# A change to a kernel

A Trainium2 kernel in raw Bass. Each change is traced through the code before it is run; then its result is given, and at the end why.

## The inputs

From the reference program:

~~~python
kernel_name = 'mk_sandwich_d2_jaxref_r8_494bf6'
~~~

The reference program's inputs, by name, type and shape:

~~~text
L0_attn_video: float32 [8, 512, 128]
L0_attn_Wq: float32 [128, 128]
L0_attn_bq: float32 [128]
L0_attn_Wk: float32 [128, 128]
L0_attn_bk: float32 [128]
L0_attn_Wv: float32 [128, 128]
L0_attn_bv: float32 [128]
L0_attn_Wo: float32 [128, 128]
L0_attn_bo: float32 [128]
L0_attn_proj: float32 [32, 8]
L0_attn_W1: float32 [512, 128]
L0_attn_b1: float32 [512]
L0_attn_W2: float32 [128, 512]
L0_attn_b2: float32 [128]
L0_attn_g2: float32 [128]
L0_attn_be2: float32 [128]
L0_attn_g3: float32 [128]
L0_attn_be3: float32 [128]
L0_ffn_in_proj_w: float32 [384, 128]
L0_ffn_in_proj_b: float32 [384]
L0_ffn_out_proj_w: float32 [128, 128]
L0_ffn_out_proj_b: float32 [128]
L0_ffn_gate_w: float32 [8, 128]
L0_ffn_gate_b: float32 [8]
L0_ffn_expert_w: float32 [8, 128, 128]
L0_ffn_expert_b: float32 [8, 128]
L0_ffn_ln1_w: float32 [128]
L0_ffn_ln1_b: float32 [128]
L0_ffn_ln2_w: float32 [128]
L0_ffn_ln2_b: float32 [128]
L1_attn_Wq: float32 [128, 128]
L1_attn_Wk: float32 [128, 128]
L1_attn_Wv: float32 [128, 128]
L1_attn_Wo: float32 [128, 128]
L1_attn_We: float32 [16, 128]
L1_ffn_gate_W: float32 [8, 128]
L1_ffn_w1_e: float32 [8, 128, 512]
L1_ffn_w3_e: float32 [8, 128, 512]
L1_ffn_w2_e: float32 [8, 512, 128]
L1_ffn_w1_s: float32 [8, 128, 64]
L1_ffn_w3_s: float32 [8, 128, 64]
L1_ffn_w2_s: float32 [8, 64, 128]
~~~

## The kernel

This version passes the check below. Parts that the changes do not touch are left out, as marked.

~~~python
from contextlib import ExitStack
import concourse.bass as bass
from concourse import mybir
F32 = mybir.dt.float32
F32R = mybir.dt.float32r
BF16 = mybir.dt.bfloat16
I32, U32 = mybir.dt.int32, mybir.dt.uint32
ALU = mybir.AluOpType
ACT = mybir.ActivationFunctionType
AXX = mybir.AxisListType.X
RMAX = bass.bass_isa.ReduceOp.max
B, S, D = 8, 512, 128
P = 128
T = S // P
H, DH = 16, 8
# ... lines 16 to 18 left out
NE = 8
LANES = 2
WIDE = 4
EPS = 1e-5
EPS_K = 1e-4
SCALE = DH ** -0.5
PADS = (NE * B * S + S) // S
class Chain:
    def __init__(self, eng, sem, per, passed):
        self.eng, self.sem, self.per, self.passed = eng, sem, per, passed
        self.b, self.n, self.base = 0, 0, 0
    def start(self, b, base=0):
        self.b, self.n, self.base = b, 0, base
    def do(self, ins):
        self.n += 1
        return ins.then_inc(self.sem, 1)
    def sync(self, but=0):
        self.eng.wait_ge(self.sem, self.b * self.per + (self.base + self.n - but))
    def end(self):
        assert self.n == self.per, f"the chain signals {self.n} times an iteration"
def bc(ap, n):
    return ap.unsqueeze(1).broadcast_to([ap.shape[0], n, ap.shape[1]])
def each(ap, n):
    return ap.unsqueeze(len(ap.shape)).broadcast_to(list(ap.shape) + [n])
def ln_stats(nc, ch, src, stats, mv):
    for t in range(T):
        ch.do(nc.vector.bn_stats(stats[:, t, :], src[:, t, :]))
    ch.sync()
    ch.eng.sem_inc(ch.passed, 1)
    for t in range(T):
        ch.do(nc.vector.bn_aggr(mv[:, t, :], stats[:, t, :]))
    ch.sync()
    return nc.vector.tensor_scalar_add(mv[:, :, 1], mv[:, :, 1], EPS)
def wide_stats(nc, ch, src, stats, mv):
    n = len(src)
    for L in range(n + 1):
# ... lines 55 to 64 left out
def ln_apply(nc, ch, dst, src, mv, rstd):
    for t in range(T):
        ch.do(nc.vector.tensor_scalar(dst[:, t, :], src[:, t, :], mv[:, t, 0:1], rstd[:, t:t + 1],
                                      ALU.subtract, ALU.mult))
# ... lines 69 to 77 left out
        def _(pool):
            numbers = sorted(sem.num for sem in sems)
            start = 0
            for n in range(1, len(numbers) + 1):
                if n == len(numbers) or numbers[n] != numbers[n - 1] + 1:
                    pool.sem_clear(range(numbers[start], numbers[n - 1] + 1))
                    start = n
def performer_layer(nc, X, ident, w, consts, padded):
    ctx = ExitStack()
    with ctx:
        sems = []
        def sem(name):
            sems.append(ctx.enter_context(nc.semaphore("pf_" + name)))
            return sems[-1]
        sb = lambda name, shape, dt=F32: ctx.enter_context(nc.sbuf_tensor("pf_" + name, shape, dt))
        sb2 = lambda name, shape, dt=F32: [sb(f"{name}{L}", shape, dt) for L in range(LANES)]
        sem2 = lambda name: [sem(f"{name}{L}") for L in range(LANES)]
# ... lines 95 to 105 left out
        ones = sb("ones", [P, 32])
        half = sb("half", [P, T])
        stats, mv, rstd = sb2("stats", [P, T, 6]), sb2("mv", [P, T, 2]), sb2("rstd", [P, T])
        y, yb, yT = sb2("y", [P, T, D]), sb2("yb", [P, T, D]), sb2("yT", [P, S])
# ... lines 110 to 121 left out
        loaded, projected, init, half_ready = sem("loaded"), sem("projected"), sem("init"), sem("half_ready")
        passed = sem("passed")
        var_ready, rstd_ready = sem2("var_ready"), sem2("rstd_ready")
        y_ready, yb_ready, yT_ps, yT_ready = sem2("y_ready"), sem2("yb_ready"), sem2("yT_ps"), sem2("yT_ready")
# ... lines 126 to 135 left out
        dve_steps, r_ready = sem2("dve_steps"), sem2("r_ready")
        PER = 4 * 3 * T - 1 + 2 * 2 + 6
        first_loads = [(wq, w["WqT"]), (wk, w["WkT"]), (wv, w["WvT"]), (bq, w["bq"]), (bk, w["bk"]),
                       (hsel, consts["hsel"]), (bv, w["bv"])]
        loads = [(bo, w["bo"]), (bmask, consts["bmask"]), (wo, w["WoT"]), (g2, w["g2"]), (be2, w["be2"]),
                 (w1, w["W1T"]), (b1, w["b1"]), (w2, w["W2T"]), (b2, w["b2"]), (g3, w["g3"]), (be3, w["be3"])]
        lanes = range(LANES)
# ... lines 143 to 152 left out
        block = ctx.enter_context(nc.Block())
# ... lines 154 to 172 left out
            def rsqrt(L, norm):
                pool.wait_ge(var_ready[L], norm + 1)
                nc.gpsimd.tensor_tensor(rstd[L][:], mv[L][:, :, 1], half[:], ALU.pow).then_inc(rstd_ready[L], 1)
# ... lines 176 to 210 left out
            def moments(L, src):
                ln_stats(nc, ch[L], src, stats[L], mv[L]).then_inc(var_ready[L], 1)
# ... lines 213 to 235 left out
                def affine(L, tile, gain, shift):
                    ch[L].do(nc.vector.tensor_tensor(tile[:], tile[:], bc(gain[:], T), ALU.mult))
                    ch[L].sync()
                    return nc.vector.tensor_tensor(tile[:], tile[:], bc(shift[:], T), ALU.add)
# ... lines 240 to 491 left out
GH = 4
NG = H // GH
CE = D // 8
HIGH, LOW = (1, 2), (0, 3)
def attention_layer(nc, X, Y, ident, w, consts, causal):
    layer = "rope_" if causal else "ctx_"
    halves = nc.dram_tensor(layer + "halves", [B, 6, D, S], F32, kind="Internal").ap()
    contexts = None if causal else nc.dram_tensor(layer + "contexts", [B, 6, CE, S], F32, kind="Internal").ap()
    guards = nc.dram_tensor(layer + "guards", [NG, P, 32], F32, kind="Internal").ap()
    KS = 96
# ... lines 502 to 508 left out
    if causal:
        STATS, AGGR, EPS_STEP, OFFSETS, NORM = 0, 1, 2, 4, 5
        AT = {"yT": 8, "rT": 12, "q": 14, "k": 15, "v": 17, "o0": 2, "o1": 10, "oT": 18, "wo": 22}
    else:
        STATS, AGGR, EPS_STEP, OFFSETS, NORM = 0, 1, 2, 4, 5
        AT = {"yT": 8, "q": 12, "k": 13, "c": 15, "v": 18, "o0": 2, "o1": 10, "oT": 17, "wo": 21}
    TURN = 6
    STATS2 = 23
    AGGR2, EPS2, OFFSETS2, NORM2 = STATS2 + 1, STATS2 + 2, STATS2 + 4, STATS2 + 6
    ctx = ExitStack()
    with ctx:
        sb = lambda name, shape, dt=F32: ctx.enter_context(nc.sbuf_tensor(layer + name, shape, dt))
        sems = []
        def sem(name):
            sems.append(ctx.enter_context(nc.semaphore(layer + name)))
            return sems[-1]
# ... lines 525 to 548 left out
        loads = [(wq, w["WqT"]), (wk, w["WkT"]), (wv, w["WvT"])]
        out_loads = [(wo, w["WoT"])]
        yT, qk, qk4 = sb("yT", [P, S]), sb("qk", [P, 2, S]), sb("qk4", [P, 4, S], F32R)
        stats, mv, rstd, nb = sb("stats", [P, T, 6]), sb("mv", [P, B, T, 2]), sb("rstd", [P, B, T]), sb("nb", [P, B, T])
        half = sb("half", [P, T])
# ... lines 554 to 559 left out
            turned, rot, rT, yb = sb("turned", [P, T, D]), sb("rot", [P, T, D]), sb("rT", [P, S]), sb("yb", [P, T, D])
            tokens = lambda c: Y[:, c * T:(c + 1) * T, :]
        else:
            we, cc, c4, y = sb("we", [P, CE]), sb("cc", [CE, 2, S]), sb("c4", [CE, 4, S], F32R), sb("y", [P, T, D])
# ... lines 564 to 567 left out
        stats2, mv2, rstd2, nb2 = sb("stats2", [P, T, 6]), sb("mv2", [P, T, 2]), sb("rstd2", [P, T]), sb("nb2", [P, T])
        loaded, out_loaded, k_clear, half_ready = sem("loaded"), sem("out_loaded"), sem("k_clear"), sem("half_ready")
# ... lines 570 to 575 left out
        dve_steps, pool_steps = sem("dve_steps"), sem("pool_steps")
        var_ready, rstd_ready, nb_ready, y_ready, turned_ready, rot_ready = sem("var_ready"), sem("rstd_ready"), sem("nb_ready"), sem("y_ready"), sem("turned_ready"), sem("rot_ready")
        yT_ps, yT_ready, rT_ps, rT_ready = sem("yT_ps"), sem("yT_ready"), sem("rT_ps"), sem("rT_ready")
# ... lines 579 to 582 left out
        var2_ready, rstd2_ready, nb2_ready, z_ready, done = sem("var2_ready"), sem("rstd2_ready"), sem("nb2_ready"), sem("z_ready"), sem("done")
        def group(b, g):
            return b + g // NG, g % NG
        within = lambda b: 0 <= b < B
        tile = lambda ap, t: ap[:, t * P:(t + 1) * P]
        by_token = lambda bank: bank[:].rearrange("p (t d) -> p t d", t=T)
        rounds = range(-2, B + 1)
        ring, side = [], []
# ... lines 591 to 601 left out
        def bank(name, b, k=0):
            return side_bank[0] if SIDE and name != "s" else s_bank[spot[name, b, k] % SR]
        ctx.callback(clear, nc, sems)
        block = ctx.enter_context(nc.Block())
# ... lines 606 to 672 left out
            def inverse_root(c):
                pool.wait_ge(var_ready, c + 1)
                nc.gpsimd.tensor_tensor(rstd[:, c], mv[:, c, :, 1], half[:], ALU.pow).then_inc(rstd_ready, 1)
            def inverse_root2(a):
                pool.wait_ge(var2_ready, a + 1)
                nc.gpsimd.tensor_tensor(rstd2[:], mv2[:, :, 1], half[:], ALU.pow).then_inc(rstd2_ready, 1)
# ... lines 679 to 805 left out
            def offsets(c):
                dve.wait_ge(rstd_ready, c + 1)
                nc.vector.scalar_tensor_tensor(nb[:, c], mv[:, c, :, 0], -1.0, rstd[:, c], ALU.mult, ALU.mult).then_inc(nb_ready, 1)
# ... lines 809 to 857 left out
            def offsets2(a):
                dve.wait_ge(rstd2_ready, a + 1)
                nc.vector.scalar_tensor_tensor(nb2[:], mv2[:, :, 0], -1.0, rstd2[:], ALU.mult, ALU.mult).then_inc(nb2_ready, 1)
# ... lines 861 to 928 left out
            def normalise(c):
                act.wait_ge(nb_ready, c + 1)
                if c and not causal:
                    act.wait_ge(yT_ps, c)
                for t in range(T):
                    last = nc.scalar.activation(tokens(c)[:, t, :], X[:, c * T + t, :], ACT.Identity, scale=rstd[:, c, t:t + 1],
                                                bias=nb[:, c, t:t + 1])
                last.then_inc(y_ready, 1)
            def keep_turned(c):
                act.wait_ge(yT_ps, c + 1)
                nc.scalar.activation(yT[:], bank("yT", c)[:], ACT.Copy).then_inc(yT_ready, 1)
# ... lines 940 to 963 left out
            def exponentials(b, n, u):
                if n % GH == 0 and u == 0 and b * NG + n // GH >= 2:
                    act.wait_ge(pv_done, (b * NG + n // GH - 1) * T)
                act.wait_ge(st_ready, (b * H + n) * 2 + u + 1)
                nc.scalar.activation(probs[n // GH % 2][:, n % GH, u * units[0]:u * units[0] + units[u]],
                                     st_bank[u][:, 0:units[u]], ACT.Exp, scale=SCALE if causal else 1.0).then_inc(p_ready, 1)
# ... lines 970 to 985 left out
            def normalise2(a):
                act.wait_ge(nb2_ready, a + 1)
                if a:
                    act.wait_ge(done, a)
                for t in range(T):
                    last = nc.scalar.activation(z[:, t, :], r[:, t, :], ACT.Identity, scale=rstd2[:, t:t + 1], bias=nb2[:, t:t + 1])
                last.then_inc(z_ready, 1)
# ... lines 993 to 1059 left out
                    last = nc.tensor.transpose(tile(bank("yT", c), t), tokens(c)[:, t, :], ident[:])
# ... lines 1061 to 1194 left out
    left = probs if k == 0 else tmp
# ... lines 1196 to 1213 left out
def gate_tokens(nc, SRC, ident, w, consts, GATES, prefix, experts=None, halves=None, values=None):
    ctx = ExitStack()
    with ctx:
        sb = lambda name, shape, dt=F32: ctx.enter_context(nc.sbuf_tensor(prefix + name, shape, dt))
        sems = []
        lanes = range(WIDE)
        IT = B // WIDE
        def sem(name):
            sems.append(ctx.enter_context(nc.semaphore(prefix + name)))
            return sems[-1]
        sb2 = lambda name, shape, dt=F32: [sb(f"{name}{L}", shape, dt) for L in lanes]
        sem2 = lambda name: [sem(f"{name}{L}") for L in lanes]
        y_bank = [ctx.enter_context(nc.psum_tensor(f"{prefix}y_bank{L}", [P, 512], F32)) for L in lanes]
        small = [ctx.enter_context(nc.psum_tensor(f"{prefix}small{L}", [P, 512], F32)) for L in lanes]
        gw, order = sb("gw", [P, NE]), sb("order", [P, NE])
        loads = [(gw, w["gateT"]), (order, consts["order"])]
        FIRST = 2
        if halves is None:
            gb, eb = sb("gb", [P, NE]), sb("eb", [NE, D])
# ... lines 1233 to 1238 left out
        stats, mv, rstd = sb2("stats", [P, T, 6]), sb2("mv", [P, T, 2]), sb2("rstd", [P, T])
        half = sb("half", [P, T])
        if halves is None:
            lg, tmp = sb("lg", [P, B * T, NE]), sb("tmp", [P, B * T, NE])
            hot, red = sb("hot", [P, 2, B * T, NE]), sb("red", [P, B * T, 2])
        loaded, half_ready, passed, dve_steps = sem("loaded"), sem("half_ready"), sem("passed"), sem("dve_steps")
        staged = [sem(f"staged{k}") for k in range(2)]
        high_ready, low_ready = sem("high_ready"), sem("low_ready")
        var_ready, rstd_ready, y_ready = sem2("var_ready"), sem2("rstd_ready"), sem2("y_ready")
        yT_ps, yf_ready, yT_kept, gate_ps = sem2("yT_ps"), sem2("yf_ready"), sem2("yT_kept"), sem2("gate_ps")
        lg_ready, e_ready, gates_ready = sem("lg_ready"), sem("e_ready"), sem("gates_ready")
        gl_ready, gT_ps, gT_ready, bias_ps, biased = sem2("gl_ready"), sem2("gT_ps"), sem2("gT_ready"), sem2("bias_ps"), sem2("biased")
        PER = (WIDE * (3 * T - 1) + WIDE if halves else 0) + WIDE
        ctx.callback(clear, nc, sems)
        block = ctx.enter_context(nc.Block())
        @block.sync
        def _(sp):
            for dst, src in loads:
                sp.dma_start(dst[:], src).then_inc(loaded, 16)
            def stage_in(e, k):
                sp.dma_start(stage[k][:, 0, :], w["w1"][e]).then_inc(staged[k], 16)
                sp.dma_start(stage[k][:, 1, :], w["w3"][e]).then_inc(staged[k], 16)
                sp.dma_start(stage[k][:, 2, :], w["w2"][e].rearrange("p c d -> p (c d)")).then_inc(staged[k], 16)
            if halves:
                for e in range(FIRST):
                    stage_in(e, e)
        @block.gpsimd
        def _(pool):
            nc.gpsimd.memset(half[:], -0.5).then_inc(half_ready, 1)
            pool.wait_ge(half_ready, 1)
            if halves:
                with pool.Fori(0, IT) as i:
                    for L in lanes:
                        pool.wait_ge(var_ready[L], i + 1)
                        nc.gpsimd.tensor_tensor(rstd[L][:], mv[L][:, :, 1], half[:], ALU.pow).then_inc(rstd_ready[L], 1)
# ... lines 1274 to 1294 left out
        def _(dve):
            ch = Chain(dve, dve_steps, PER, passed)
            with dve.Fori(0, IT) as i:
                ch.start(i)
                tiles = [bass.ds((i * WIDE + L) * T, T) for L in lanes]
                if halves:
                    for L, last in enumerate(wide_stats(nc, ch, [SRC[:, tiles[L], :] for L in lanes], stats, mv)):
                        last.then_inc(var_ready[L], 1)
                    for L in lanes:
                        x = SRC[:, tiles[L], :]
                        dve.wait_ge(rstd_ready[L], i + 1)
# ... lines 1306 to 1310 left out
                        last.then_inc(y_ready[L], 1)
# ... lines 1312 to 1315 left out
                else:
                    for L in lanes:
                        nc.vector.tensor_copy(y[L][:], SRC[:, tiles[L], :]).then_inc(y_ready[L], 1)
                dve.wait_ge(loaded, 16 * len(loads))
                for L in lanes:
                    dve.wait_ge(gate_ps[L], i + 1)
                    logits = small[L][:, 0:T * NE].rearrange("p (t e) -> p t e", e=NE)
# ... lines 1323 to 1328 left out
            if halves:
                for e in range(FIRST):
                    dve.wait_ge(high_ready, e + 1)
                    nc.vector.tensor_tensor(low[:, e], stage[e][:], high[:, e].bitcast(F32), ALU.subtract).then_inc(low_ready, 1)
            else:
                ch.start(0, IT * PER)
                ch.sync()
                shift_logits(nc, ch, lg, red).then_inc(lg_ready, 1)
# ... lines 1337 to 1340 left out
                keep_chosen(nc, ch, lg, hot, GATES).then_inc(gates_ready, 1)
                dve.wait_ge(gates_ready, 1)
                with dve.Fori(0, IT) as i:
                    for L in lanes:
                        nc.vector.tensor_copy(gl[L][:], GATES[:, bass.ds((i * WIDE + L) * T, T), :]).then_inc(gl_ready[L], 1)
                    for L in lanes:
                        own = SRC[:, bass.ds((i * WIDE + L) * T, T), :]
                        dve.wait_ge(bias_ps[L], i + 1)
                        nc.vector.tensor_tensor(own, y_bank[L][:].rearrange("p (t d) -> p t d", t=T), own, ALU.add).then_inc(biased[L], 1)
        @block.tensor
        def _(pe):
            with pe.Fori(0, IT) as i:
                for L in lanes:
                    pe.wait_ge(y_ready[L], i + 1)
# ... lines 1355 to 1357 left out
                pe.wait_ge(loaded, 16 * len(loads))
# ... lines 1359 to 1366 left out
            if not halves:
                pe.wait_ge(lg_ready, 1)
                with pe.Fori(0, IT) as i:
                    for L in lanes:
                        pe.wait_ge(gl_ready[L], i + 1)
                        for t in range(T):
                            last = nc.tensor.transpose(small[L][0:NE, t * P:(t + 1) * P], gl[L][:, t, :], ident[:])
                        last.then_inc(gT_ps[L], 1)
                    for L in lanes:
                        pe.wait_ge(gT_ready[L], i + 1)
                        for t in range(T):
                            last = nc.tensor.matmul(y_bank[L][:, t * P:(t + 1) * P], gT[L][:, t * P:(t + 1) * P], eb[:],
                                                    start=True, stop=True)
# ... lines 1380 to 1512 stand in the diff
    G, GN = 2, B * T // 2
    DX = D + 2
    XR, YR, RING, LAG, WR = 5, 3, 4, 3, 3
    TILES = [("shared", b) for b in range(FRONT)] + [("routed", j) for j in range(NT)] + [("shared", b) for b in range(FRONT, B)]
    N = len(TILES)
    LOADS = [None] + list(range(NT)) + ([None] if FRONT < B else [])
    uses = [0 if k == "shared" and n < FRONT else n + 1 if k == "routed" else NT + 1 for k, n in TILES]
    last_use = {s: max(i for i in range(N) if uses[i] == s) for s in range(len(LOADS))}
    routed_before = lambda i: sum(1 for k, _ in TILES[:i] if k == "routed")
    M = N * FC
    ctx = ExitStack()
    with ctx:
        sems = []
        def sem(name):
            sems.append(ctx.enter_context(nc.semaphore("sw_" + name)))
            return sems[-1]
        sb = lambda name, shape, dt=F32: ctx.enter_context(nc.sbuf_tensor("sw_" + name, shape, dt))
        ps = lambda name: ctx.enter_context(nc.psum_tensor("sw_" + name, [P, 512], F32))
        xs, ys = consts["xs"], nc.dram_tensor("sw_ys", [2 * B * S, D], F32, kind="Internal").ap()
# ... lines 1532 to 1534 left out
        logits = d_bank
        gw, order, tables, marks = sb("gw", [P, NE]), sb("order", [P, NE]), sb("tables", [P, 3, P]), sb("marks", [P, NE + 64 + NT + NE])
        upper, before, same, ones = (sb(n, [P, P], BF16) for n in ("upper", "before", "same", "ones"))
        ids, half = sb("ids", [P, B * T, 2]), sb("half", [P, T])
        YT, rows = sb("YT", [P, B * S]), sb("rows", [P, B * T, 2, DX])
        lg, tmp = sb("lg", [P, B * T, NE]), sb("tmp", [P, B * T, NE])
        hot, red = sb("hot", [P, 2, B * T, NE]), sb("red", [P, B * T, 2])
# ... lines 1542 to 1555 left out
        chosen = [rows[:, b * T:(b + 1) * T, :, 0:D] for b in range(B)]
        stats, mv, rstd, nb = sb("stats", [P, 2, T, 6]), sb("mv", [P, 2 * B, T, 2]), sb("rstd", [P, 2 * B, T]), sb("nb", [P, 2 * B, T])
        first_loaded, tables_loaded, ids_loaded, half_ready = sem("first_loaded"), sem("tables_loaded"), sem("ids_loaded"), sem("half_ready")
        tables_ready, ones_ready, ids_ready = sem("tables_ready"), sem("ones_ready"), sem("ids_ready")
        dve_steps, passed = sem("dve_steps"), sem("passed")
        var_ready, rstd_ready, nb_ready, y_ready, copied = sem("var_ready"), sem("rstd_ready"), sem("nb_ready"), sem("y_ready"), sem("copied")
        flip_ps, yT_ready, logit_ps = sem("flip_ps"), sem("yT_ready"), sem("logit_ps")
# ... lines 1563 to 1570 left out
        halfway, added, z_ready, done, out_stored = sem("halfway"), sem("added"), sem("z_ready"), sem("done"), sem("out_stored")
# ... lines 1572 to 1581 left out
        block = ctx.enter_context(nc.Block())
        @block.sync
        def _(sp):
# ... lines 1585 to 1620 left out
            def turn(b):
                pe.wait_ge(y_ready, b + 1)
                if b >= 4:
                    pe.wait_ge(yT_ready, b - 3)
                for t in range(T):
                    last = nc.tensor.transpose(tile(flips[b % 4], t), rows[:, b * T + t, 0, 0:D], ident[:])
                last.then_inc(flip_ps, 1)
# ... lines 1628 to 1717 left out
            def normalise(b):
                act.wait_ge(nb_ready, b + 1)
                for t in range(T):
                    last = nc.scalar.activation(rows[:, b * T + t, 0, 0:D], X[:, b * T + t, :], ACT.Identity, scale=rstd[:, b, t:t + 1],
                                                bias=nb[:, b, t:t + 1])
                last.then_inc(y_ready, 1)
# ... lines 1724 to 1805 left out
            def rsqrt(n):
                pool.wait_ge(var_ready, n + 1)
                nc.gpsimd.tensor_tensor(rstd[:, n], mv[:, n, :, 1], half[:], ALU.pow).then_inc(rstd_ready, 1)
# ... lines 1809 to 1860 left out
        def _(dve):
            ch = Chain(dve, dve_steps, 0, passed)
            ch.start(0)
            def moments(n, src):
                for t in range(T):
                    last = nc.vector.bn_stats(stats[:, n % 2, t, :], src[:, t, :])
                ch.do(last)
                ch.sync()
                for t in range(T):
                    last = nc.vector.bn_aggr(mv[:, n, t, :], stats[:, n % 2, t, :])
                ch.do(last)
                ch.sync()
                nc.vector.tensor_scalar_add(mv[:, n, :, 1], mv[:, n, :, 1], EPS).then_inc(var_ready, 1)
            def offsets(n):
                dve.wait_ge(rstd_ready, n + 1)
                nc.vector.scalar_tensor_tensor(nb[:, n], mv[:, n, :, 0], -1.0, rstd[:, n], ALU.mult, ALU.mult).then_inc(nb_ready, 1)
# ... lines 1877 to 1976 left out
            def second_sum(b):
                dve.wait_ge(halfway, b + 1)
                pair = chosen[b]
                nc.vector.tensor_tensor(pair[:, :, 0, :], pair[:, :, 0, :], pair[:, :, 1, :], ALU.add).then_inc(added, 1)
                dve.wait_ge(added, b + 1)
            def residual(b):
                dve.wait_ge(z_ready, b + 1)
                x = X[:, b * T:(b + 1) * T, :]
                nc.vector.tensor_tensor(x, x, chosen[b][:, :, 1, :], ALU.add).then_inc(done, 1)
            moments(0, X[:, 0:T, :])
            for b in range(B):
# ... lines 1988 to 1993 left out
                if b == 1:
                    dve.wait_ge(tables_loaded, 16 * len(table_loads))
                    for k, dst in enumerate((upper, before, same)):
                        nc.vector.tensor_copy(dst[:], tables[:, k, :]).then_inc(tables_ready, 1)
# ... lines 1998 to 2036 left out
def build(nc, dram, out):
    ctx = ExitStack()
    with ctx:
        X = ctx.enter_context(nc.sbuf_tensor("X", [P, B * T, D], F32))
        ident = ctx.enter_context(nc.sbuf_tensor("ident", [P, P], F32))
        x_loaded, padded = ctx.enter_context(nc.semaphore("x_loaded")), ctx.enter_context(nc.semaphore("padded"))
        consts = dict(dram, xs=nc.dram_tensor("sw_xs", [PADS * S, D + 2], F32, kind="Internal").ap())
        first = slice(0, LANES * T)
        x_dram = dram["video"].rearrange("b (t p) d -> p (b t) d", p=P)
        with nc.Block() as block:
            @block.sync
            def _(sp):
                sp.dma_start(ident[:], dram["ident"]).then_inc(x_loaded, 16)
                sp.dma_start(X[:, first, :], x_dram[:, first, :]).then_inc(x_loaded, 16)
# ... lines 2051 to 2059 stand in the diff
    import numpy as np
    i = {k: np.asarray(v) for k, v in i.items()}
    con = np.ascontiguousarray
    rows = lambda a: con(np.broadcast_to(a.reshape(1, -1), (P, a.size)))
    col = lambda a: con(a.reshape(-1, P).T)
    chunks = lambda a: con(a.reshape(-1, P, a.shape[-1]).transpose(1, 0, 2))
    d = {"video": i["L0_attn_video"]}
    p = "L0_attn_"
    for n in ("Wq", "Wk", "Wv", "Wo", "W1"):
# ... lines 2069 to 2073 left out
    for n in ("bv", "bo", "b2", "g2", "be2", "g3", "be3"):
        d[p + n] = rows(i[p + n])
    p = "L0_ffn_"
    order = np.arange(D).reshape(H, DH).T.reshape(-1)
    for n, k in (("q", 0), ("k", 1), ("v", 2)):
        own = k * D + (np.arange(D) if n == "v" else order)
        d[p + "W" + n + "T"] = con(i[p + "in_proj_w"][own].T)
        d[p + "b" + n] = (rows if n == "v" else col)(i[p + "in_proj_b"][own])
# ... lines 2082 to 2088 stand in the diff
    for n in ("Wq", "Wk", "Wv", "Wo", "We"):
        d[p + n + "T"] = con((i[p + n][order] if n in ("Wq", "Wk") else i[p + n]).T)
    p = "L1_ffn_"
    d[p + "gateT"] = con(i[p + "gate_W"].T)
    parts = [np.concatenate([i[p + n + "_e"], i[p + n + "_s"].transpose(1, 0, 2).reshape(1, D, F)]) for n in ("w1", "w3")]
    parts.append(np.concatenate([i[p + "w2_e"], i[p + "w2_s"].reshape(1, F, D)]).reshape(NE + 1, FC, P, D).transpose(0, 2, 1, 3).reshape(NE + 1, P, F))
    d[p + "all"] = con(np.stack(parts, axis=2))
    f = np.float32
# ... lines 2097 to 2119 left out
def kernel(**inputs):
# ... lines 2121 to 2125 left out
    dram = {k: nc.dram_tensor("in_" + k, a.shape, mybir.dt.from_np(a.dtype), kind="ExternalInput").ap()
# ... lines 2127 to 2131 left out
~~~

## The check

Each version is built for the chip and then run in the instruction-level simulator with its race detector on. The run must end, and the outputs must be finite and agree with the reference within bounds. A version can fail by a data race, a semaphore race, a deadlock, NaN or inf, wrong values, a read of memory that it has not written, or a refusal by the build. The simulator fills memory that was never written with NaN and refuses most reads of bytes that still belong to an earlier tile.

## Change 1, to the kernel above

~~~diff
--- before.py
+++ after.py
@@ -1380,133 +1380,345 @@
                         last.then_inc(bias_ps[L], 1)
                     for L in lanes:
                         pe.wait_ge(biased[L], i + 1)
-def mixture_layer(nc, X, Y, ident, w, consts):
+def mixture_weights(nc, ctx, w, consts):
+    sb = lambda name, shape: ctx.enter_context(nc.sbuf_tensor("mo_" + name, shape, F32))
+    loaded = ctx.enter_context(nc.semaphore("mo_loaded"))
+    we, gw, gb, order, gain, shift = sb("we", [P, NE * D]), sb("gw", [P, NE]), sb("gb", [P, NE]), sb("order", [P, NE]), sb("gain", [P, D]), sb("shift", [P, D])
+    loads = [(we, w["expertT"]), (gw, w["gateT"]), (gb, w["gate_b"]), (order, consts["order"]), (gain, w["ln2_w"]), (shift, w["ln2_b"])]
+    with nc.Block() as block:
+        @block.sync
+        def _(sp):
+            for dst, src in loads:
+                sp.dma_start(dst[:], src).then_inc(loaded, 16)
+    return we, gw, gb, order, gain, shift, loaded, len(loads)
+def mixture_layer(nc, X, Y, ident, weights, w, consts):
+    DX = 5
+    AX = NE - DX
+    GB = 2
+    GT = GB * T
+    SLOTS = T * DX
+    BANKS = 3
+    STATS, AGGR, EPS_SLOT, OFFSETS = 10, 12, 14, 19
+    STATS2, AGGR2, EPS2, OFFSETS2, RESIDUAL = 15, 17, 19, 2, 18
+    LOGITS, GATES = 14, 3
+    we, gw, gb, order, gain, shift, mix_loaded, n_loads = weights
     ctx = ExitStack()
     with ctx:
-        gates = ctx.enter_context(nc.sbuf_tensor("mo_gates", [P, B * T, NE], F32))
-        YT = ctx.enter_context(nc.sbuf_tensor("mo_YT", [P, B * S], F32))
-        gate_tokens(nc, Y, ident, w, consts, gates, "mg_", values=YT)
+        sb = lambda name, shape, dt=F32: ctx.enter_context(nc.sbuf_tensor("mo_" + name, shape, dt))
         sems = []
         def sem(name):
             sems.append(ctx.enter_context(nc.semaphore("mo_" + name)))
             return sems[-1]
-        lanes = range(LANES)
-        sb = lambda name, shape, dt=F32: ctx.enter_context(nc.sbuf_tensor("mo_" + name, shape, dt))
-        sb2 = lambda name, shape, dt=F32: [sb(f"{name}{L}", shape, dt) for L in lanes]
-        sem2 = lambda name: [sem(f"{name}{L}") for L in lanes]
-        pb = [[ctx.enter_context(nc.psum_tensor(f"mo_pb{L}{i}", [P, 1024], F32)) for i in range(2)] for L in lanes]
-        we, gain, shift = sb("we", [P, NE * D]), sb("gain", [P, D]), sb("shift", [P, D])
-        loads = [(gain, w["ln2_w"]), (shift, w["ln2_b"])]
-        yT, g = sb2("yT", [P, S]), sb2("g", [P, T, NE])
-        acc, z = sb2("acc", [P, T, D]), sb2("z", [P, T, D])
-        stats, mv, rstd = sb2("stats", [P, T, 6]), sb2("mv", [P, T, 2]), sb2("rstd", [P, T])
+        pb = [ctx.enter_context(nc.psum_tensor(f"mo_pb{k}", [P, NE * D], F32)) for k in range(BANKS)]
+        side = ctx.enter_context(nc.psum_tensor("mo_side", [P, S], F32))
+        lp = ctx.enter_context(nc.psum_tensor("mo_lp", [P, S], F32))
+        ones, eb, ebr, eb3 = sb("ones", [P, P], BF16), sb("eb", [P, NE * D]), sb("ebr", [P, NE * D]), sb("eb3", [P, NE * D], BF16)
+        xT = sb("xT", [P, B, S])
+        lg, tmp, gates = sb("lg", [P, B * T, NE]), sb("tmp", [P, B * T, NE]), sb("gates", [P, B * T, NE])
+        hot, red = sb("hot", [P, 2, B * T, NE]), sb("red", [P, B * T, 2])
+        aw, acc = [sb(f"aw{k}", [P, AX, T, D]) for k in range(2)], [sb(f"acc{k}", [P, T, D]) for k in range(2)]
+        q, z = sb("q", [P, T, D]), [sb(f"z{k}", [P, T, D]) for k in range(2)]
+        n1, n2 = [sb(f"n1{k}", [P, T, D]) for k in range(2)], sb("n2", [P, T, D])
+        stats, stats2 = sb("stats", [P, T, 6]), sb("stats2", [P, T, 6])
+        mv, mv2 = sb("mv", [P, B, T, 2]), sb("mv2", [P, B, T, 2])
+        rstd, rstd2, nb, nb2 = sb("rstd", [P, B, T]), sb("rstd2", [P, B, T]), sb("nb", [P, B, T]), sb("nb2", [P, B, T])
         half = sb("half", [P, T])
-        we_loaded = sem("we_loaded")
-        loaded, half_ready, passed = sem("loaded"), sem("half_ready"), sem("passed")
-        yT_ready, ex_ps, ex_used, dve_steps = sem2("yT_ready"), sem2("ex_ps"), sem2("ex_used"), sem2("dve_steps")
-        var_ready, rstd_ready, z_ready, z_done = sem2("var_ready"), sem2("rstd_ready"), sem2("z_ready"), sem2("z_done")
-        scaled = sem2("scaled")
-        PER = 1 + T * NE - 2 + 6 * T - 1 + 1
+        half_ready, dve_steps, pool_steps = sem("half_ready"), sem("dve_steps"), sem("pool_steps")
+        ones_ready, eb_loaded, eb_ready = sem("ones_ready"), sem("eb_loaded"), sem("eb_ready")
+        xT_ps, xT_ready, lp_ready, shifted, exp_ready, gates_ready = sem("xT_ps"), sem("xT_ready"), sem("lp_ready"), sem("shifted"), sem("exp_ready"), sem("gates_ready")
+        ex_ps, added, weighted, z_ready = sem("ex_ps"), sem("added"), sem("weighted"), sem("z_ready")
+        var_ready, rstd_ready, nb_ready, n1_ready, y_ready = sem("var_ready"), sem("rstd_ready"), sem("nb_ready"), sem("n1_ready"), sem("y_ready")
+        var2_ready, rstd2_ready, nb2_ready, n2_ready, done = sem("var2_ready"), sem("rstd2_ready"), sem("nb2_ready"), sem("n2_ready"), sem("done")
+        within = lambda b: 0 <= b < B
+        tile = lambda ap, t: ap[:, t * P:(t + 1) * P]
+        turned = lambda c: pb[BANKS - 1][:, 0:S] if c == 1 else side[:]
+        rounds = range(B + 3)
         ctx.callback(clear, nc, sems)
         block = ctx.enter_context(nc.Block())
         @block.sync
         def _(sp):
-            for k in range(2):
-                cols = slice(k * 512, (k + 1) * 512)
-                sp.dma_start(we[:, cols], w["expertT"][:, cols]).then_inc(we_loaded, 16)
-            for dst, src in loads:
-                sp.dma_start(dst[:], src).then_inc(loaded, 16)
+            sp.dma_start(eb[:], w["expert_b"]).then_inc(eb_loaded, 16)
+        @block.tensor
+        def _(pe):
+            def turn(c):
+                if c >= 2:
+                    pe.wait_ge(xT_ready, c)
+                for t in range(T):
+                    last = nc.tensor.transpose(tile(turned(c), t), Y[:, c * T + t, :], ident[:])
+                last.then_inc(xT_ps, 1)
+            def logits(c):
+                pe.wait_ge(xT_ready, c + 1)
+                if c == 0:
+                    pe.wait_ge(mix_loaded, 16 * n_loads)
+                if c >= GB:
+                    pe.wait_ge(shifted, c // GB)
+                for t in range(T):
+                    k = (c % GB * T + t) * NE
+                    last = nc.tensor.matmul(lp[:, k:k + NE], tile(xT[:, c], t), gw[:], start=True, stop=True)
+                last.then_inc(lp_ready, 1)
+            def experts(b, t):
+                n = b * T + t
+                if n >= BANKS:
+                    pe.wait_ge(added, n - BANKS + 1)
+                    pe.wait_ge(weighted, n - BANKS + 1)
+                for k in range(2):
+                    cols = slice(k * 512, (k + 1) * 512)
+                    nc.tensor.matmul(pb[n % BANKS][:, cols], tile(xT[:, b], t), we[:, cols], start=True, stop=False)
+                if n == 0:
+                    pe.wait_ge(ones_ready, 1)
+                    pe.wait_ge(eb_ready, 1)
+                for k in range(2):
+                    cols = slice(k * 512, (k + 1) * 512)
+                    last = nc.tensor.matmul(pb[n % BANKS][:, cols], ones[:], eb3[:, cols], start=False, stop=True)
+                last.then_inc(ex_ps, 1)
+            turn(0)
+            turn(1)
+            logits(0)
+            logits(1)
+            for b in range(B):
+                ahead = b % GB == 0 and b + GB < B
+                for t in range(T):
+                    experts(b, t)
+                    if ahead and t == 0:
+                        turn(b + 2)
+                    if ahead and t == 1:
+                        logits(b + 2)
+                        turn(b + 3)
+                    if ahead and t == 2:
+                        logits(b + 3)
         @block.gpsimd
         def _(pool):
+            ch = Chain(pool, pool_steps, 0, None)
+            ch.start(0)
+            def inverse_root(a):
+                if a == 0:
+                    pool.wait_ge(half_ready, 1)
+                pool.wait_ge(var_ready, a + 1)
+                nc.gpsimd.tensor_tensor(rstd[:, a], mv[:, a, :, 1], half[:], ALU.pow).then_inc(rstd_ready, 1)
+            def inverse_root2(a):
+                pool.wait_ge(var2_ready, a + 1)
+                nc.gpsimd.tensor_tensor(rstd2[:, a], mv2[:, a, :, 1], half[:], ALU.pow).then_inc(rstd2_ready, 1)
+            def add_weighted(a):
+                pool.wait_ge(weighted, (a + 1) * T)
+                ch.sync()
+                ch.do(nc.gpsimd.tensor_tensor(q[:], aw[a % 2][:, 0], aw[a % 2][:, 1], ALU.add))
+                ch.sync()
+                ch.do(nc.gpsimd.tensor_tensor(q[:], q[:], aw[a % 2][:, 2], ALU.add))
+                ch.sync()
+                pool.wait_ge(added, (a + 1) * T)
+                if a >= 2:
+                    pool.wait_ge(n1_ready, a - 1)
+                nc.gpsimd.tensor_tensor(z[a % 2][:], q[:], acc[a % 2][:], ALU.add).then_inc(z_ready, 1)
+            def affine(a):
+                pool.wait_ge(n1_ready, a + 1)
+                ch.do(nc.gpsimd.tensor_tensor(n1[a % 2][:], n1[a % 2][:], bc(gain[:], T), ALU.mult))
+                ch.sync()
+                nc.gpsimd.tensor_tensor(n1[a % 2][:], n1[a % 2][:], bc(shift[:], T), ALU.add).then_inc(y_ready, 1)
+            nc.gpsimd.memset(ones[:], 1.0).then_inc(ones_ready, 1)
             nc.gpsimd.memset(half[:], -0.5).then_inc(half_ready, 1)
-            pool.wait_ge(half_ready, 1)
-            with pool.Fori(0, B // LANES) as i:
-                def rsqrt(L, k):
-                    pool.wait_ge(var_ready[L], i * 2 + k + 1)
-                    nc.gpsimd.tensor_tensor(rstd[L][:], mv[L][:, :, 1], half[:], ALU.pow).then_inc(rstd_ready[L], 1)
-                for L in lanes:
-                    rsqrt(L, 0)
-                pool.wait_ge(loaded, 16 * len(loads))
-                for L in lanes:
-                    pool.wait_ge(z_ready[L], i + 1)
-                    nc.gpsimd.tensor_tensor(z[L][:], z[L][:], bc(gain[:], T), ALU.mult).then_inc(scaled[L], 1)
-                    pool.wait_ge(scaled[L], i + 1)
-                    nc.gpsimd.tensor_tensor(z[L][:], z[L][:], bc(shift[:], T), ALU.add).then_inc(z_done[L], 1)
-                for L in lanes:
-                    rsqrt(L, 1)
+            for b in rounds:
+                if within(b - 1):
+                    add_weighted(b - 1)
+                if within(b - 2):
+                    affine(b - 2)
+                if within(b - 1):
+                    inverse_root(b - 1)
+                if within(b - 2):
+                    inverse_root2(b - 2)
         @block.vector
         def _(dve):
-            ch = [Chain(dve, dve_steps[L], PER, passed) for L in lanes]
-            with dve.Fori(0, B // LANES) as i:
-                tiles = [bass.ds((i * LANES + L) * T, T) for L in lanes]
-                def combine(L, pair):
-                    dve.wait_ge(ex_ps[L], i * 2 + pair + 1)
-                    for e in range(NE):
-                        for k in range(2):
-                            t = 2 * pair + k
-                            ch[L].sync(but=1 if e else 0)
-                            before = Y[:, tiles[L], :][:, t, :] if e == 0 else acc[L][:, t, :]
-                            last = nc.vector.scalar_tensor_tensor(acc[L][:, t, :], pb[L][k][:, e * D:(e + 1) * D],
-                                                                  g[L][:, t, e:e + 1], before, ALU.mult, ALU.add)
-                            if k == 0 or e < NE - 1:
-                                ch[L].do(last)
-                    last.then_inc(ex_used[L], 1)
-                for L in lanes:
-                    ch[L].start(i)
-                    ch[L].do(nc.vector.tensor_copy(g[L][:], gates[:, tiles[L], :]))
-                for pair in range(2):
-                    for L in lanes:
-                        combine(L, pair)
-                for L in lanes:
-                    dve.wait_ge(ex_used[L], i * 2 + 2)
-                    ln_stats(nc, ch[L], acc[L], stats[L], mv[L]).then_inc(var_ready[L], 1)
-                for L in lanes:
-                    dve.wait_ge(rstd_ready[L], i * 2 + 1)
+            ch = Chain(dve, dve_steps, 0, None)
+            ch.start(0)
+            gate_step, tile_step = [0] * (B // GB), [0] * (B * T)
+            def split_bias():
+                dve.wait_ge(eb_loaded, 16)
+                ch.do(nc.vector.tensor_copy(eb3[:], eb[:]))
+                ch.sync()
+                ch.do(nc.vector.tensor_tensor(ebr[64:128, :], eb[64:128, :], eb3[64:128, :], ALU.subtract))
+                ch.sync()
+                ch.do(nc.vector.tensor_copy(eb3[64:128, :], ebr[64:128, :]))
+                ch.sync()
+                ch.do(nc.vector.tensor_tensor(ebr[96:128, :], ebr[96:128, :], eb3[96:128, :], ALU.subtract))
+                ch.sync()
+                nc.vector.tensor_copy(eb3[96:128, :], ebr[96:128, :]).then_inc(eb_ready, 1)
+            def gate(G, i):
+                tiles = slice(G * GT, (G + 1) * GT)
+                l, p = lg[:, tiles, :], tmp[:, tiles, :]
+                top, low = red[:, tiles, 0], red[:, tiles, 1]
+                if i not in (1, 4):
+                    dve.wait_ge(dve_steps, gate_step[G])
+                if i == 1:
+                    dve.wait_ge(lp_ready, (G + 1) * GB)
+                    ch.do(nc.vector.tensor_tensor(l, lp[:, 0:GT * NE].rearrange("p (t e) -> p t e", e=NE), bc(gb[:], GT), ALU.add))
+                if i == 2:
+                    ch.do(nc.vector.tensor_reduce(top, l, AXX, ALU.max))
+                if i == 3:
+                    nc.vector.tensor_tensor(l, l, each(top, NE), ALU.subtract).then_inc(shifted, 1)
+                if i == 4:
+                    dve.wait_ge(exp_ready, G + 1)
+                    ch.do(nc.vector.tensor_reduce(low, l, AXX, ALU.add))
+                if i == 5:
+                    ch.do(nc.vector.reciprocal(top, low))
+                if i == 6:
+                    ch.do(nc.vector.tensor_tensor(l, l, each(top, NE), ALU.mult))
+                for k in range(2):
+                    left, chosen, step = p if k else l, hot[:, k, tiles], i - (13 if k else 7)
+                    if step == 0:
+                        ch.do(nc.vector.tensor_reduce(top, left, AXX, ALU.max))
+                    if step == 1:
+                        ch.do(nc.vector.tensor_tensor(chosen, left, each(top, NE), ALU.is_equal))
+                    if step == 2:
+                        ch.do(nc.vector.tensor_tensor(chosen, chosen, bc(order[:], GT), ALU.mult))
+                    if step == 3:
+                        ch.do(nc.vector.tensor_reduce(low, chosen, AXX, ALU.max))
+                    if step == 4:
+                        ch.do(nc.vector.tensor_tensor(chosen, chosen, each(low, NE), ALU.is_equal))
+                if i == 12:
+                    ch.do(nc.vector.scalar_tensor_tensor(p, hot[:, 0, tiles], -2.0, l, ALU.mult, ALU.add))
+                if i == 18:
+                    ch.do(nc.vector.tensor_tensor(hot[:, 0, tiles], hot[:, 0, tiles], hot[:, 1, tiles], ALU.add))
+                if i == 19:
+                    nc.vector.tensor_tensor(gates[:, tiles, :], hot[:, 0, tiles], l, ALU.mult).then_inc(gates_ready, 1)
+                gate_step[G] = ch.n
+            def add_expert(n, e):
+                b, t = n // T, n % T
+                mine = acc[b % 2][:, t, :]
+                if e == 0:
+                    dve.wait_ge(ex_ps, n + 1)
+                    if t == 0 and b % GB == 0:
+                        dve.wait_ge(gates_ready, b // GB + 1)
+                    if t == 0 and b >= 2:
+                        dve.wait_ge(z_ready, b - 1)
+                else:
+                    dve.wait_ge(dve_steps, tile_step[n])
+                last = nc.vector.scalar_tensor_tensor(mine, pb[n % BANKS][:, e * D:(e + 1) * D], gates[:, n, e:e + 1],
+                                                      mine if e else Y[:, n, :], ALU.mult, ALU.add)
+                if e == DX - 1:
+                    last.then_inc(added, 1)
+                else:
+                    ch.do(last)
+                tile_step[n] = ch.n
+            def moments(a, k):
+                if k == 0:
+                    dve.wait_ge(z_ready, a + 1)
                     for t in range(T):
-                        last = nc.vector.tensor_scalar(z[L][:, t, :], acc[L][:, t, :], mv[L][:, t, 0:1], rstd[L][:, t:t + 1],
-                                                       ALU.subtract, ALU.mult)
-                        if t < T - 1:
-                            ch[L].do(last)
-                    last.then_inc(z_ready[L], 1)
-                for L in lanes:
-                    dve.wait_ge(z_done[L], i + 1)
-                    ln_stats(nc, ch[L], z[L], stats[L], mv[L]).then_inc(var_ready[L], 1)
-                for L in lanes:
-                    dve.wait_ge(rstd_ready[L], i * 2 + 2)
-                    ln_apply(nc, ch[L], acc[L], z[L], mv[L], rstd[L])
-                for L in lanes:
-                    ch[L].sync()
-                    x = X[:, tiles[L], :]
-                    ch[L].do(nc.vector.tensor_tensor(x, x, acc[L][:], ALU.add))
-                for L in lanes:
-                    ch[L].sync()
-                    ch[L].end()
+                        last = nc.vector.bn_stats(stats[:, t, :], z[a % 2][:, t, :])
+                    ch.do(last)
+                if k == 1:
+                    ch.sync()
+                    for t in range(T):
+                        last = nc.vector.bn_aggr(mv[:, a, t, :], stats[:, t, :])
+                    ch.do(last)
+                if k == 2:
+                    ch.sync()
+                    nc.vector.tensor_scalar_add(mv[:, a, :, 1], mv[:, a, :, 1], EPS).then_inc(var_ready, 1)
+            def offsets(a):
+                dve.wait_ge(rstd_ready, a + 1)
+                nc.vector.scalar_tensor_tensor(nb[:, a], mv[:, a, :, 0], -1.0, rstd[:, a], ALU.mult, ALU.mult).then_inc(nb_ready, 1)
+            def moments2(a, k):
+                if k == 0:
+                    dve.wait_ge(y_ready, a + 1)
+                    for t in range(T):
+                        last = nc.vector.bn_stats(stats2[:, t, :], n1[a % 2][:, t, :])
+                    ch.do(last)
+                if k == 1:
+                    ch.sync()
+                    for t in range(T):
+                        last = nc.vector.bn_aggr(mv2[:, a, t, :], stats2[:, t, :])
+                    ch.do(last)
+                if k == 2:
+                    ch.sync()
+                    nc.vector.tensor_scalar_add(mv2[:, a, :, 1], mv2[:, a, :, 1], EPS).then_inc(var2_ready, 1)
+            def offsets2(a):
+                dve.wait_ge(rstd2_ready, a + 1)
+                nc.vector.scalar_tensor_tensor(nb2[:, a], mv2[:, a, :, 0], -1.0, rstd2[:, a], ALU.mult, ALU.mult).then_inc(nb2_ready, 1)
+            def residual(a):
+                dve.wait_ge(n2_ready, a + 1)
+                x = X[:, a * T:(a + 1) * T, :]
+                nc.vector.tensor_tensor(x, x, n2[:], ALU.add).then_inc(done, 1)
+            split_bias()
+            dve.wait_ge(mix_loaded, 16 * n_loads)
+            for i in range(1, 20):
+                gate(0, i)
+            for b in rounds:
+                for s in range(SLOTS):
+                    n, k = b * T + s // DX, s % DX
+                    own, e = (n, k // 2) if k % 2 else (n - 1, k // 2 + 2)
+                    if 0 <= own < B * T:
+                        add_expert(own, e)
+                    for i in (1, 2, 3):
+                        if b % GB == 0 and b + GB < B and s == LOGITS + 2 * (i - 1):
+                            gate(b // GB + 1, i)
+                    if b % GB == 1 and b + 1 < B and 0 <= s - GATES < 16:
+                        gate((b + 1) // GB, s - GATES + 4)
+                    if within(b - 1):
+                        for i, slot in enumerate((STATS, AGGR, EPS_SLOT)):
+                            if s == slot:
+                                moments(b - 1, i)
+                        if s == OFFSETS:
+                            offsets(b - 1)
+                    if within(b - 2):
+                        for i, slot in enumerate((STATS2, AGGR2, EPS2)):
+                            if s == slot:
+                                moments2(b - 2, i)
+                    if within(b - 3):
+                        if s == OFFSETS2:
+                            offsets2(b - 3)
+                        if s == RESIDUAL:
+                            residual(b - 3)
         @block.scalar
         def _(act):
-            with act.Fori(0, B // LANES) as i:
-                for L in lanes:
-                    nc.scalar.activation(yT[L][:], YT[:, bass.ds((i * LANES + L) * S, S)], ACT.Copy).then_inc(yT_ready[L], 1)
-                for L in lanes:
-                    act.wait_ge(ex_ps[L], i * 2 + 2)
-        @block.tensor
-        def _(pe):
-            pe.wait_ge(we_loaded, 32)
-            with pe.Fori(0, B // LANES) as i:
-                for pair in range(2):
-                    for L in lanes:
-                        if pair == 0:
-                            pe.wait_ge(yT_ready[L], i + 1)
-                        else:
-                            pe.wait_ge(ex_used[L], i * 2 + 1)
-                        for k in range(2):
-                            t = 2 * pair + k
-                            for half_row in range(2):
-                                cols = slice(half_row * 512, (half_row + 1) * 512)
-                                last = nc.tensor.matmul(pb[L][k][:, cols], yT[L][:, t * P:(t + 1) * P], we[:, cols],
-                                                        start=True, stop=True)
-                        last.then_inc(ex_ps[L], 1)
-                for L in lanes:
-                    pe.wait_ge(ex_used[L], i * 2 + 2)
+            def keep_turned(c):
+                act.wait_ge(xT_ps, c + 1)
+                nc.scalar.activation(xT[:, c], turned(c), ACT.Copy).then_inc(xT_ready, 1)
+            def exponentials(G):
+                tiles = slice(G * GT, (G + 1) * GT)
+                act.wait_ge(shifted, G + 1)
+                nc.scalar.activation(lg[:, tiles, :], lg[:, tiles, :], ACT.Exp).then_inc(exp_ready, 1)
+            def weigh(b, t):
+                n = b * T + t
+                act.wait_ge(ex_ps, n + 1)
+                if t == 0:
+                    act.wait_ge(gates_ready, b // GB + 1)
+                    if b >= 2:
+                        act.wait_ge(z_ready, b - 1)
+                for k in range(AX):
+                    e = DX + k
+                    last = nc.scalar.activation(aw[b % 2][:, k, t, :], pb[n % BANKS][:, e * D:(e + 1) * D], ACT.Copy,
+                                                scale=gates[:, n, e:e + 1])
+                last.then_inc(weighted, 1)
+            def normalise(a):
+                act.wait_ge(nb_ready, a + 1)
+                if a >= 2:
+                    act.wait_ge(n2_ready, a - 1)
+                for t in range(T):
+                    last = nc.scalar.activation(n1[a % 2][:, t, :], z[a % 2][:, t, :], ACT.Identity, scale=rstd[:, a, t:t + 1],
+                                                bias=nb[:, a, t:t + 1])
+                last.then_inc(n1_ready, 1)
+            def normalise2(a):
+                act.wait_ge(nb2_ready, a + 1)
+                if a:
+                    act.wait_ge(done, a)
+                for t in range(T):
+                    last = nc.scalar.activation(n2[:, t, :], n1[a % 2][:, t, :], ACT.Identity, scale=rstd2[:, a, t:t + 1],
+                                                bias=nb2[:, a, t:t + 1])
+                last.then_inc(n2_ready, 1)
+            keep_turned(0)
+            keep_turned(1)
+            exponentials(0)
+            for b in rounds:
+                ahead = b % GB == 0 and b + GB < B
+                for t in range(T):
+                    if within(b):
+                        if b % GB == 1 and b + 1 < B and t == 0:
+                            exponentials((b + 1) // GB)
+                        weigh(b, t)
+                    if within(b - 2) and t == 0:
+                        normalise(b - 2)
+                    if ahead and t in (1, 2):
+                        keep_turned(b + 1 + t)
+                    if within(b - 3) and t == 1:
+                        normalise2(b - 3)
 def routed_layer(nc, X, ident, w, consts, out, padded):
     FRONT = 8
     NT, SEG, NONE = 23, B * S, 1 << 20
@@ -2051,9 +2263,10 @@
                 sp.wait_ge(x_loaded, 32)
         w = lambda prefix: {k[len(prefix):]: v for k, v in dram.items() if k.startswith(prefix)}
         performer_layer(nc, X, ident, w("L0_attn_"), consts, padded)
-        with nc.sbuf_tensor("Y", [P, B * T, D], F32) as Y:
+        with nc.sbuf_tensor("Y", [P, B * T, D], F32) as Y, ExitStack() as held:
+            weights = mixture_weights(nc, held, w("L0_ffn_"), dram)
             attention_layer(nc, X, Y, ident, w("L0_ffn_"), dram, True)
-            mixture_layer(nc, X, Y, ident, w("L0_ffn_"), dram)
+            mixture_layer(nc, X, Y, ident, weights, w("L0_ffn_"), dram)
         attention_layer(nc, X, None, ident, w("L1_attn_"), dram, False)
         routed_layer(nc, X, ident, w("L1_ffn_"), consts, out, padded)
 def layouts(i):
@@ -2082,7 +2295,8 @@
     d[p + "WoT"] = con(i[p + "out_proj_w"].T)
     d[p + "gateT"] = con(i[p + "gate_w"].T)
     d[p + "expertT"] = con(i[p + "expert_w"].transpose(2, 0, 1)).reshape(D, NE * D)
-    d[p + "expert_b"] = i[p + "expert_b"]
+    d[p + "expert_b"] = np.zeros((P, NE * D), np.float32)
+    d[p + "expert_b"][[0, 64, 96]] = i[p + "expert_b"].reshape(1, NE * D)
     for n in ("out_proj_b", "gate_b", "ln1_w", "ln1_b", "ln2_w", "ln2_b"):
         d[p + n] = rows(i[p + n])
     p = "L1_attn_"
~~~

### Trace

1. The hunks, in order.
 - `mixture_weights` is new. It allocates six SBUF buffers and `mo_loaded`, and issues six DMAs in a block that contains no wait.
 - `mixture_layer` is rewritten. PSUM is `pb[0..2]` of `[P, 1024]` plus `side` and `lp`. All five engines are re-staged, and DVE takes experts 0..4 while ACT takes 5..7.
 - `build` loads the weights before the first attention layer and holds them in `held`.
 - `layouts` makes `expert_b` a `[P, 1024]` array with the bias in rows 0, 64 and 96.

2. Space. Each `pb` takes 4 KiB, or two banks, so three take six. `side` and `lp` take one each, which makes 8 of 8. In SBUF the large new items are `xT` 16 KiB, `aw` 12, `we` 4, `eb` and `ebr` 8, and the `acc`/`z`/`n1`/`q`/`n2` group 16. With X and Y at 32 KiB the sum is far below 208 KiB.

3. Bias. Does the split read unwritten rows? The DMA fills all 128 rows of `eb`. `eb3` first takes bf16 of every row. Rows 64.. take the residual, and rows 96.. take the second residual. The all-ones matmul sums rows 0, 64 and 96, giving high, middle and low parts. Each operand starts at partition 64 or 96, with both inputs in one quadrant. `eb_ready` and `ones_ready` guard n=0. `start=True` on each 512-column bank comes before its `start=False` bias matmul, so the accumulation is sound.

4. Weight loads. DVE and PE wait for `16 * n_loads` = 96. Pool reads `gain` and `shift` in `affine` without that wait. It waits `n1_ready`, which follows ACT's wait on `nb_ready`, which DVE raises after its own wait for 96. The chain closes it.

5. Transposes. `turn(1)` writes `pb[2][:, 0:512]`. `experts(0, 2)` writes it again, but `logits(1)` already waited `xT_ready >= 2`. `turn(2)` and `turn(3)` on `side` wait 2 and 3. `logits(2)` waits `xT_ready >= 3` and `shifted >= 1`; `logits(4)` waits `shifted >= 2`, raised in round 0 at s=18. The `lp` reuse is covered.

6. DVE slots. With DX=5, k=1 and 3 give e=0 and 1 of tile n; k=0, 2, 4 give e=2, 3, 4 of tile n-1. Each later step waits `tile_step[n]`. Tile 0 runs at s=1, 3, 5, 7, 9. The last, tile 31, ends in round 8 at s=4. All tiles get five steps.

7. Deadlock, round b=4. `experts(4, 0)` has n=16 and waits `added >= 14` and `weighted >= 14`; both come from round 3. DVE `moments(3, 0)` at s=10 waits `z_ready >= 4`, which needs `added >= 16`, reached at s=4. `gate(3, 1)` at s=14 waits `lp_ready >= 8`, from `logits(7)`, behind `experts(4, 2)`, ACT `weigh(4, 2)` and `keep_turned(7)`. These need only earlier counts. `moments2(2, 0)` at s=15 waits `y_ready >= 3`, from Pool `affine(2)`, after ACT `normalise(2)` at t=0. `residual(1)` at s=18 waits `n2_ready >= 2`, from ACT at t=1, whose `nb2_ready` came at s=2. `offsets(3)` at s=19 waits `rstd_ready >= 4`; Pool is past `affine(2)`. No cycle appears. Rounds 8 to 10 only drain.

8. Reuse. `acc` and `aw` at b=2 wait `z_ready >= 1`. `z[0]` at a=2 waits `n1_ready >= 1`. `n1[0]` at a=2 waits `n2_ready >= 1`. `n2` waits `done`. `q` is rewritten after Pool observed `var_ready` of the previous a, which follows that a's `z_ready`. Each is closed.

9. Gates. Steps 1..3 go through `shifted`, ACT Exp and `exp_ready`; step 4 omits the `dve_steps` wait but gets its order through `exp_ready`. Steps 5..19 wait `gate_step[G]`. For G=1, i=4..19 occupy s=3..18 of round 1, before round 2 reads `gates`. The values are a softmax masked to the two chosen experts. The bodies of `shift_logits` and `keep_chosen` are left out, so an exact comparison is not possible.

10. PSUM sharing. Do DVE and ACT ever read the same bank at once? DVE reads `pb[n % BANKS][:, e * D:(e + 1) * D]` for e=0..4, columns 0..639. ACT reads e=5..7, columns 640..1023. The second bank begins at column 512. Expert 4, columns 512..639, is therefore in the bank ACT reads. Both engines gate only on `ex_ps >= n + 1`. ACT's next conditions are gates and old `z_ready`; DVE's are `tile_step[n]`. No wait puts `weighted` before DVE's e=4, or `added` before ACT's reads. For n=0, DVE reads e=4 at s=9 while ACT may be in e=5..7 of tile 0, on the same 128 partitions.

11. Do two reads count? The Trainium skill's PSUM page says that any two of TensorE, ScalarE and VectorE on one bank and quadrant at the same time raise the collision, reads against reads included, and disjoint columns do not help. The pair is unordered for every tile. PE writes are separated from both readers by `added` and `weighted`, so this pair is the open one.

12. Semaphore lifetime. `mo_loaded` is not in the `sems` given to `clear`, so it still holds 96 when `held` exits. The next attention layer allocates its own `loaded` and others. If that number is handed out again, a wait for 64 would pass before its DMAs land. The order of reuse is not printed, so this stays a possible second fault.

13. Weighing. Dataflow, counts and buffer turns hold. The unordered ScalarE and VectorE reads of the second bank of each `pb` are visible in the printed code and match the bank-conflict rule. The stale `mo_loaded` would also lead to unordered weight reads. The forecast is a data race of the bank-conflict kind; the main uncertainty is whether the detector counts read against read.

Verdict before the run: it fails with a data race (chance of passing: 42 in 100).

### Result

The version failed with a data race.

~~~text
PsumBankConflict: PSUM bank conflict (core 0): DVE READ(mo_pb0) and the earlier Activation READ(mo_pb0) both use PSUM bank 1, partitions 0-31, and nothing orders them: the earlier instruction is Activation instruction #582 and engine DVE is only synchronized with Activation instructions through #579.
Prior Instruction I-9839 : ACT Activation out=[dt.float32@mo_aw0_set+1024:[[1536, 128], [1, 128]]] in=[dt.float32@mo_pb0_set+896:[[1024, 128], [1, 128]], 0, dt.float32@mo_gates_set+7:[[256, 128], [1, 1]], 0] func=ActivationFunctionType.Copy  update:S[mo_weighted]++1
Current Instruction I-9157 : DVE TensorScalarPtr wait:S[mo_dve_steps]>=26 out=[dt.float32@mo_acc0_set:[[512, 128], [1, 128]]] in=[dt.float32@mo_pb0_set+512:[[1024, 128], [1, 128]], dt.float32@mo_gates_set+4:[[256, 128], [1, 1]], dt.float32@mo_acc0_set:[[512, 128], [1, 128]]] op0=AluOpType.mult reverse0=False op1=AluOpType.add reverse1=False apply_transpose=False is_tensor_scalar_addr=False is_scalar_tensor_tensor=True is_tensor_tensor_scan=False negate_second_output=False  update:S[mo_added]++1
~~~

## Trying a fix

Step 10's pair: DVE reads `mo_pb0_set+512`, expert 4 of tile 0, after `mo_dve_steps` 26; Activation reads `+896`, expert 7, both bank 1. DVE's last step must wait for `weighted`; the reverse wait would cycle through `keep_turned`. Step 12's unreset `mo_loaded` also needs `clear`.

~~~diff
--- before.py
+++ after.py
@@ -1391,4 +1391,5 @@
             for dst, src in loads:
                 sp.dma_start(dst[:], src).then_inc(loaded, 16)
+    ctx.callback(clear, nc, [loaded])
     return we, gw, gb, order, gain, shift, loaded, len(loads)
 def mixture_layer(nc, X, Y, ident, weights, w, consts):
@@ -1592,4 +1593,6 @@
                 else:
                     dve.wait_ge(dve_steps, tile_step[n])
+                if e == DX - 1:
+                    dve.wait_ge(weighted, n + 1)
                 last = nc.vector.scalar_tensor_tensor(mine, pb[n % BANKS][:, e * D:(e + 1) * D], gates[:, n, e:e + 1],
                                                       mine if e else Y[:, n, :], ALU.mult, ALU.add)
~~~

`weighted >= n + 1` puts every ACT read of tile n before DVE's expert 4; experts 0 to 3 stay in the other bank. `weigh(b, t)` needs only earlier DVE slots, so no cycle appears, and its increments come from one engine. `clear` runs before `mo_loaded` is released. Residual risks are its partly printed body and a race or wrong value that the first stop hid. Chance of passing: 83 in 100.

The patched version passed the check.

The run confirms that the wait removes the conflict and brings no deadlock; the patched version was not run on a chip. The patch cures the fault and gives up the overlap of expert 4 with ACT's three reads of the same tile. Experts 0 to 3, in the other bank, may still overlap them. Nothing here proves "also needs `clear`".

## Why change 1 failed

The deciding rule is in the message and in the Trainium skill's PSUM page: two engines must not be in one bank and quadrant at once, reads against reads and disjoint columns included. Before the change only DVE read `pb`, and `ex_ps` and `ex_used` kept PE's writes apart from it. By that page an overlap on a chip gives status 1004 and mostly wrong read data, so the outputs on a chip could be wrong.

The trace in hindsight. The forecast was right. Steps 10 and 11 decided it. Step 11's "The pair is unordered for every tile" is false. At s=14 of round 0 DVE waits `lp_ready >= 4`, which follows `keep_turned(3)`, issued after `weigh(0, 2)`; tile 2's e=4 comes at s=19. In round 1 the wait `exp_ready >= 2` at s=3 covers tile 3, whose e=4 is at s=4. Step 10's "No wait puts `weighted` before DVE's e=4" is false for these two tiles and for tile 1: DVE's wait `ex_ps >= 3` at s=11 follows `logits(2)`, which waits for `keep_turned(2)`, issued after `weigh(0, 1)`, and tile 1's e=4 comes at s=14. It is false for tiles 9 to 11 and 17 to 19 too. It holds for tile 0, which the message names. Step 3's "Each operand starts at partition 64 or 96" is false for the first copy, which starts at 0. The result settles step 13's doubt: reads against reads count. Step 12's leftover 96 in `mo_loaded` was real in the failing version, but its harm rests on an unprinted reuse order. Step 13's "would also lead to unordered weight reads" is therefore too strong: the failing run stopped earlier, and the patched version clears the semaphore. Step 9 left the gate comparison open on omitted bodies.

To carry over. When a change splits the reading of one PSUM tensor between VectorE and ScalarE, convert each engine's columns to banks of 512 fp32 and look for an order, by a direct wait or through other engines, between the two readers of any bank that they share in the same 32-partition quadrant.
